# A change to a kernel

A Trainium2 kernel in raw Bass. Each change is traced through the code before it is run; then its result is given, and at the end why.

## The inputs

From the reference program:

~~~python
kernel_name = 'mk_gnn_resnorm_d1_gnn_r32_3bf533'
~~~

The reference program's inputs, by name, type and shape:

~~~text
x: float32 [3125, 128]
src: int32 [100000]
dst: int32 [100000]
edge_type_8: int32 [100000]
node_type_8: int32 [3125]
L0_gnn_Wk: float32 [2, 8, 128, 128]
L0_gnn_Wq: float32 [2, 8, 128, 128]
L0_gnn_Wv: float32 [2, 8, 128, 128]
L0_gnn_Wa: float32 [2, 8, 128, 128]
L0_gnn_pri: float32 [2, 8, 8]
L0_gnn_Watt: float32 [2, 8, 8, 16, 16]
L0_gnn_Wmsg: float32 [2, 8, 8, 16, 16]
L0_gnn_skip: float32 [2, 8]
L0_gnn_ln_g: float32 [2, 128]
L0_gnn_ln_b: float32 [2, 128]
L0_gnn_Wff: float32 [128, 128]
L0_gnn_bff: float32 [128]
~~~

## The kernel

This version passes the check below. Parts that the changes do not touch are left out, as marked.

~~~python
from contextlib import ExitStack, contextmanager
import numpy as np
import concourse.bass as bass
from concourse import mybir
F32 = mybir.dt.float32
BF16 = mybir.dt.bfloat16
I32 = mybir.dt.int32
ALU = mybir.AluOpType
ACT = mybir.ActivationFunctionType
AX = mybir.AxisListType
ds = bass.ds
P = 128
NODES, HID = 3125, 128
EDGES = 100000
HEADS, HS = 8, 16
TYPES, RELS, LAYERS = 8, 8, 2
EPS = 1e-5
NP = 125
NT = NODES // NP
BT = 5
NBATCH = NT // BT
BN = BT * NP
KEY_CUT = 3 * NP
EP = 125
EC = EDGES // EP
EB = 4
BLOCKS = EDGES // EB
ROW_TILES = 4
GR = ROW_TILES * P
GROUPS = -(-(BLOCKS + NODES) // GR)
ROWS = GROUPS * GR
TILES = ROWS // P
SLOTS = ROW_TILES * EB
RC = ROWS // P
HALF = TILES // 2
# ... lines 36 to 45 stand in the diff
FLOOR = -1e29
RESET = -1e31
class Steps:
    def __init__(self, engine, sem):
        self.engine, self.sem, self.count, self.steps = engine, sem, 0, 0
    def step(self, instruction):
        instruction.then_inc(self.sem, 1)
        self.count = self.count + 1
        self.steps += 1
    def wait(self):
        self.engine.wait_ge(self.sem, self.count)
    def chained(self, instruction):
        self.step(instruction)
        self.wait()
# ... lines 60 to 66 left out
        self.count = start + trips * steps_each
START, DMA_START = 1, 16
class Arena:
    def __init__(self, whole):
        self.whole, self.used = whole, 0
    def take(self, shape, dt=F32, rows=P):
        count = int(np.prod(shape))
        words = -(-count * (2 if dt == BF16 else 4) // 64) * 16
        ap = self.whole[0:rows, self.used:self.used + words]
        self.used += words
        if dt != F32:
            ap = ap.bitcast(dt)
        ap = ap[:, 0:count]
        if len(shape) > 1:
            names = "abcd"[:len(shape)]
            ap = ap.rearrange(f"p ({' '.join(names)}) -> p {' '.join(names)}", **dict(zip(names, shape)))
        return ap
def build(nc, x, src, dst, etype, ntype, Wk, Wq, Wv, Wa, pri, Watt, Wmsg, skip, ln_g, ln_b, Wff, bff, out):
    ctx = ExitStack()
    with ctx:
        def sb(name, shape, dt=F32):
            return ctx.enter_context(nc.sbuf_tensor(name, shape, dt))
        def sem(name):
            return ctx.enter_context(nc.semaphore(name))
# ... lines 91 to 97 stand in the diff
        row_node_int = dram("row_node_int", [ROWS], I32)
        query_table = dram("query_table", [NODES + P, HID])
        line_table = dram("line_table", [NODES * RELS, LINE])
        row_table = dram("row_table", [ROWS, OUT_LINE])
# ... lines 102 to 114 stand in the diff
        alpha_part = sb("alpha_part", [NP, NT])
        alpha = sb("alpha", [NP, NT])
        type_col = sb("type_col", [NP, NT], I32)
        type_col_f = sb("type_col_f", [NP, NT])
        skip_sig = sb("skip_sig", [P, TYPES])
# ... lines 120 to 126 left out
        info = sb("info", [NP, NT, 4], I32)
        block_of = sb("block_of", [P, TILES], I32)
        node_of = sb("node_of", [P, TILES])
        tile_base = sb("tile_base", [P, TILES])
        codes = sb("codes", [P, TILES * EB], I32)
        limit = sb("limit", [P, TILES * EB])
        first_nodes = sb("first_nodes", [1, TILES], I32)
# ... lines 134 to 138 left out
        scratch = sb("scratch", [P, 1600])
        area = sb("area", [P, 12288])
        lines_arena = Arena(lines[:, :, :, :].rearrange("p a b c -> p (a b c)"))
        scratch_arena = Arena(scratch[:, :])
        area_arena = Arena(area[:, :])
# ... lines 144 to 160 stand in the diff
        held = lines_arena.take([2, RC])
        row_out = lines_arena.take([3, RC])
        node_int = lines_arena.take([RC], I32)
        last_col = lines_arena.take([2])
        last_row = lines_arena.take([P + 1], F32, 2)
        prior_row = lines_arena.take([P], F32, 2)
        prior_col = lines_arena.take([2])
        tile_rows = lines_arena.take([2, 2, P], F32, HALF)
        base_row = lines_arena.take([TILES], F32, 1)
        block_idx = [lines_arena.take([PART], I32) for _ in range(2)]
        block_in = [lines_arena.take([PART, 2 * EB], I32) for _ in range(2)]
        slot_ok = [lines_arena.take([PART, EB]) for _ in range(2)]
        last_idx = sb("last_idx", [NP, BT], I32)
        table_rows = [area_arena.take([RELS, LINE], F32, NP) for _ in range(BT)]
        query_out = area_arena.take([BT, HID], F32, NP)
        area_arena.used = 0
# ... lines 177 to 186 left out
        area_arena.used = 0
        slot_idx = [sb(f"slot_idx{u}", [P, SLOTS], I32) for u in range(2)]
        window = [area_arena.take([ROW_TILES, HID]) for _ in range(2)]
        row_info = [area_arena.take([2, GR]) for _ in range(2)]
        spread = area_arena.take([ROW_TILES, P])
        score = [area_arena.take([ROW_TILES, EB, HEADS]) for _ in range(2)]
        row_max = [area_arena.take([ROW_TILES, HEADS]) for _ in range(2)]
        row_den = [area_arena.take([ROW_TILES, HEADS]) for _ in range(2)]
        prob = [area_arena.take([ROW_TILES, EB, HEADS]) for _ in range(2)]
        max_wide = area_arena.take([ROW_TILES, HEADS, HS])
        den_wide = area_arena.take([ROW_TILES, HEADS, HS])
        run_max = [area_arena.take([GR + 1]) for _ in range(2)]
        factor = area_arena.take([2, GR])
        scaled = area_arena.take([2, GR])
        run_sum = [area_arena.take([2, GR]) for _ in range(2)]
        out_rows = [sb(f"out_rows{u}", [P, ROW_TILES, OUT_LINE]) for u in range(2)]
        ps = ctx.enter_context(nc.psum_tensor("ps", [P, 8, 512], F32))
        s_const = sem("const_ready")
        s_turns = sem("gather_turns")
        s_edges_in = sem("edges_in")
        s_weights_in = sem("weights_in")
        s_small_in = sem("small_in")
        s_late_in = sem("output_weights_in")
        s_emb_in = sem("emb_in")
        s_dve = sem("vector_steps")
# ... lines 212 to 220 stand in the diff
        s_info_dram = sem("node_info_out")
        s_info_in = sem("node_info_in")
        s_zeros = sem("zeros_ready")
        s_zero_out = sem("markers_zeroed")
        s_marks_out = sem("markers_out")
        s_marks_in = sem("markers_in")
        s_idx_vec = sem("index_vector")
# ... lines 228 to 233 left out
        s_blk_used = [sem(f"blocks_used{u}") for u in range(2)]
        s_rel = sem("relation_matrices_ready")
        s_et = sem("embedding_transposed")
        s_etc = sem("embedding_copied")
        s_mask = sem("masked_ready")
# ... lines 239 to 241 left out
        s_q = sem("queries_ready")
        s_qc = sem("queries_copied")
        s_q_out = sem("queries_out")
        s_tk = sem("key_lines_ready")
        s_tv = sem("value_lines_ready")
        s_tkc = sem("key_lines_copied")
        s_tvc = sem("value_lines_copied")
# ... lines 249 to 255 left out
        s_rq = sem("row_queries_ready")
        s_prod = sem("products_ready")
# ... lines 258 to 267 left out
        s_half_used = [sem(f"values_summed{k}") for k in range(2)]
        s_mt = sem("maximum_transposed")
        s_ut = sem("row_totals_transposed")
        s_run = sem("running_maximum_ready")
        s_grow = sem("growth_started")
        s_fac_in = sem("factor_exponents_ready")
        s_fac = sem("factors_ready")
        s_scaled = sem("totals_scaled")
        s_sums = sem("running_sums_ready")
        s_back = sem("rows_transposed_back")
        s_row = sem("rows_copied")
# ... lines 279 to 281 left out
        s_ag = sem("aggregates_ready")
        s_at = sem("aggregates_transposed")
        s_atc = sem("aggregates_copied")
        s_am = sem("masked_aggregates_ready")
        s_y = sem("outputs_ready")
        s_yu = sem("outputs_used")
        s_hu = sem("head_used")
# ... lines 289 to 292 left out
        s_emb = sem("embedding_ready")
# ... lines 294 to 296 left out
        s_htc = sem("head_copied")
        s_hy = sem("head_ready")
        s_xa = sem("input_again")
        s_var2 = sem("final_variance_ready")
# ... lines 301 to 307 stand in the diff
        def part_uses(u):
# ... lines 309 to 315 stand in the diff
            for t, a in ((dst_i, dst), (src_i, src), (ety_i, etype)):
                sp.dma_start(t, a.rearrange("(p c) -> p c", p=EP)).then_inc(s_edges_in, 16)
            sp.dma_start(emb[:, :, :], x.rearrange("(t p) d -> p t d", p=NP)).then_inc(s_emb_in, 16)
            type_int = masked[:, :, :].rearrange("p a b -> p (a b)")[:, 0:NODES].bitcast(I32)
            for t, a in ((type_int, ntype.partition_broadcast(P)),
                         (type_col[:, :], ntype.rearrange("(t p) -> p t", p=NP)),
                         (wff[:, :], Wff), (bff_row[:, :], bff.partition_broadcast(P))):
                with nc.allow_non_contiguous_dma("types of the nodes"):
                    sp.dma_start(t, a).then_inc(s_small_in, 16)
            def node_weights(l):
                for k, w in enumerate((Wk, Wv, Wq)):
                    sp.dma_start(weights[:, :, k, :], w[l].rearrange("t i o -> i t o")).then_inc(s_weights_in, 16)
                sp.wait_ge(s_rel, 1)
                for h in range(HEADS):
                    part = slice(h * HS, (h + 1) * HS)
                    for k, w in enumerate((Watt, Wmsg)):
                        sp.dma_start(rel_mats[part, k, :, part], w[l, h].rearrange("r i o -> i r o")).then_inc(s_weights_in, 16)
                    sp.dma_start(pri_scale[part, :], pri[l, h].partition_broadcast(HS)).then_inc(s_weights_in, 16)
            def output_weights(l):
                if l > 0:
                    sp.wait_ge(s_emb, START + NBATCH * l)
# ... lines 337 to 342 left out
            sp.wait_ge(s_zeros, 1)
            sp.dma_start(query_table[NODES:NODES + P, :], zeros[:, :]).then_inc(s_pad_out, 16)
            sp.wait_ge(s_blocks_ready, 2)
            sp.dma_start(block_lines.rearrange("(p b) c -> p b c", p=EP), blk).then_inc(s_blocks_out, 16)
# ... lines 347 to 356 stand in the diff
            sp.dma_start(row_node.rearrange("k (p r) -> p k r", p=P), row_out[:, 0:2, :]).then_inc(s_rows_out, 16)
            sp.dma_start(row_block.rearrange("(p r) -> p r", p=P), row_out[:, 2, :]).then_inc(s_rows_out, 16)
            sp.dma_start(row_node_int.rearrange("(p r) -> p r", p=P), node_int).then_inc(s_rows_out, 16)
            sp.wait_ge(s_rows_out, 48)
            sp.dma_start(tile_rows[:, 0, :, :], row_node[0].rearrange("(k q p) -> q k p", k=2, p=P)).then_inc(s_rows_in, 16)
            sp.dma_start(tile_rows[:, 1, :, :], row_block.rearrange("(k q p) -> q k p", k=2, p=P)).then_inc(s_rows_in, 16)
            with nc.allow_non_contiguous_dma("first rows of the tiles"):
                sp.dma_start(base_row, row_node[0:1, :].rearrange("o (t p) -> o t p", p=P)[:, :, 0]).then_inc(s_rows_in, 16)
                sp.dma_start(first_nodes[:, :], row_node_int.rearrange("(o t p) -> o t p", o=1, p=P)[:, :, 0]).then_inc(s_rows_in, 16)
            def node_stores(l):
                with sp.Fori(0, NBATCH) as b:
                    for j in range(BT):
                        sp.wait_ge(s_tkc, START + (l * NBATCH + b) * BT + (j + 1))
                        sp.wait_ge(s_tvc, START + (l * NBATCH + b) * BT + (j + 1))
                        sp.dma_start(line_table.rearrange("(t p r) c -> t p (r c)", p=NP, r=RELS)[ds(b * BT + j, 1)].rearrange("o p c -> p (o c)"),
                                     table_rows[j].rearrange("p r c -> p (r c)")).then_inc(s_t_out[j], 16)
                    sp.wait_ge(s_qc, START + l * NBATCH + b + 1)
                    sp.dma_start(query_table[0:NODES, :].rearrange("(t p) d -> p t d", p=NP)[:, ds(b * BT, BT), :],
                                 query_out).then_inc(s_q_out, 16)
            def edge_loads(l, g, half, u, first):
                if not first:
                    sp.wait_ge(s_prod, START + l * GROUPS + g - 1)
                sp.dma_start(slot_idx[u][:, :], codes[:, ds(g * SLOTS, SLOTS)]).then_inc(s_idx_in[u], 16)
                if not first:
                    sp.wait_ge(s_rq, START + l * GROUPS + g - 1)
                    sp.wait_ge(s_fac_in, START + l * GROUPS + g - 1)
                for t in range(ROW_TILES):
                    node = sp.value_load(first_nodes[0:1, ds(g * ROW_TILES + t, 1)], min_val=0, max_val=NODES - 1)
                    sp.dma_start(window[u][:, t, :], query_table[ds(node, P), :]).then_inc(s_win_in[u], 16)
                sp.dma_start(row_info[u], row_node.rearrange("k (g r) -> g k r", r=GR)[ds(g, 1)].rearrange("o k r -> (o k) r").partition_broadcast(P)).then_inc(s_ri_in[u], 16)
            for l in range(LAYERS):
# ... lines 388 to 392 left out
                if l == 0:
                    sp.wait_ge(s_rows_in, 16 * BLK_LOADS)
                    for u in range(2):
                        sp.wait_ge(s_blk_used[u], START + NBATCH)
# ... lines 397 to 404 left out
            with sp.Fori(0, NBATCH) as b:
                sp.wait_ge(s_res, START + b)
                sp.wait_ge(s_lr_in, 16 * BT * (NBATCH * (LAYERS - 1) + b + 1))
                sp.dma_start(x_again, x.rearrange("(t p) d -> p t d", p=NP)[:, ds(b * BT, BT), :]).then_inc(s_xa, 16)
                sp.wait_ge(s_res, START + b + 1)
                sp.dma_start(out.rearrange("(t p) d -> p t d", p=NP)[:, ds(b * BT, BT), :], result).then_inc(s_out, 16)
            sp.wait_ge(s_out, DMA_START + 16 * NBATCH)
        @block.gpsimd
        def _(pool):
            own = Steps(pool, s_pool)
            def turn_counted():
                pool.sem_inc(s_turns, 1)
# ... lines 417 to 442 stand in the diff
                for u in range(2):
                    pool.wait_ge(s_blk_used[u], START + b)
                    pool.tensor_copy(block_idx[u], block_of[:, ds((2 * b + u) * PART, PART)]).then_inc(s_blk_idx[u], 1)
                    pool.wait_ge(s_blk_idx[u], b + 1)
                    turn_counted()
                    for t in range(PART):
                        pool.indirect_dma_start(out=block_in[u][:, t, :], out_offset=None, in_=block_lines,
                                                in_offset=bass.IndirectOffsetOnAxis(ap=block_idx[u][:, t:t + 1], axis=0)
                                                ).then_inc(s_blk_in[u], 16)
            def gathers(l, g, half, u, first):
                pool.wait_ge(s_idx_in[u], 16 * (l * part_uses(u) + half + 1))
                for k in range(SLOTS):
                    if k in (0, SLOTS // 2):
                        if not first:
                            pool.wait_ge(s_half_used[k * 2 // SLOTS], START + l * GROUPS + g - 1)
                        turn_counted()
                    pool.indirect_dma_start(out=lines[:, u, k, :], out_offset=None, in_=line_table,
                                            in_offset=bass.IndirectOffsetOnAxis(ap=slot_idx[u][:, k:k + 1], axis=0)
                                            ).then_inc(s_kv_in[u], 16)
            for l in range(LAYERS):
                for j in range(BT):
                    pool.wait_ge(s_t_out[j], DMA_START + 16 * NBATCH * (l + 1))
                gathers(l, 0, 0, 0, True)
                with pool.Fori(0, PAIRS) as i:
                    gathers(l, 1 + 2 * i, i, 1, False)
                    gathers(l, 2 + 2 * i, i + 1, 0, False)
                for u in range(2):
                    pool.wait_ge(s_row_out[u], DMA_START + 16 * (l + 1) * part_uses(u))
                with pool.Fori(0, NBATCH) as b:
                    pool.wait_ge(s_ag, START + l * NBATCH + b)
                    pool.tensor_copy(last_idx[:, :], info[:, ds(b * BT, BT), 3]).then_inc(s_li, 1)
                    pool.wait_ge(s_li, l * NBATCH + b + 1)
                    turn_counted()
                    for j in range(BT):
                        pool.indirect_dma_start(out=last_rows[:, j, :], out_offset=None, in_=row_table,
                                                in_offset=bass.IndirectOffsetOnAxis(ap=last_idx[:, j:j + 1], axis=0)
                                                ).then_inc(s_lr_in, 16)
        @block.tensor
        def _(pe):
            def bank(k, rows, a, b):
                return ps[0:rows, k, a:b]
# ... lines 484 to 512 stand in the diff
                mm.then_inc(ready, 1)
            def node_stage(l):
                pe.wait_ge(s_rel, l + 2)
                pe.wait_ge(s_weights_in, 16 * NODE_LOADS * (l + 1))
                if l == 0:
                    pe.wait_ge(s_block_of, 3)
                def batch_transposed(b):
                    n = l * NBATCH + b
                    pe.wait_ge(s_etc, START + n)
                    pe.wait_ge(s_cur, n + 1)
                    transposed(current, s_et)
                def turn(b, more):
                    n = l * NBATCH + b
                    pe.wait_ge(s_mask, START + n + 1)
                    pe.wait_ge(s_tkc, START + n * BT)
                    pe.wait_ge(s_tvc, START + n * BT)
                    for k in range(2):
                        for part, (lo, hi) in enumerate(((0, KEY_CUT), (KEY_CUT, BN))):
                            for t in range(TYPES):
                                mm = pe.matmul(bank(2 + 2 * k + part, P, 0, hi - lo), weights[:, t, k, :], masked[:, t, lo:hi],
                                               start=(t == 0), stop=(t == TYPES - 1))
                        mm.then_inc(s_kt, 1)
                    pe.wait_ge(s_qc, START + n)
                    for j in range(BT):
                        for t in range(TYPES):
                            mm = pe.matmul(wide(6, NP, j * HID, (j + 1) * HID), masked[:, t, j * NP:(j + 1) * NP], weights[:, t, 2, :],
                                           start=(t == 0), stop=(t == TYPES - 1))
                    mm.then_inc(s_q, 1)
# ... lines 541 to 543 left out
                    for j in range(BT):
                        for k, (ready, copied) in enumerate(((s_tk, s_tkc), (s_tv, s_tvc))):
                            pe.wait_ge(copied, START + n * BT + j)
                            for half in range(2):
                                mm = pe.matmul(bank(2 + 2 * k + half, NP, 0, 512), kv_t[:, k, j * NP:(j + 1) * NP],
                                               rel_mats[:, k, half * 4:half * 4 + 4, :].rearrange("p r d -> p (r d)"), start=True, stop=True)
                            mm.then_inc(ready, 1)
# ... lines 551 to 554 left out
            def row_queries(l, g, half, u):
                pe.wait_ge(s_win_in[u], 16 * ROW_TILES * (l * part_uses(u) + half + 1))
                pe.wait_ge(s_spread, l * GROUPS + g + 1)
                pe.wait_ge(s_prod, START + l * GROUPS + g)
                for t in range(ROW_TILES):
                    mm = pe.matmul(bank(0, P, t * P, (t + 1) * P), spread[:, t, :], window[u][:, t, :], start=True, stop=True)
                mm.then_inc(s_rq, 1)
            def transposes(l, g, u, first):
# ... lines 563 to 566 left out
                for t in range(ROW_TILES):
                    mm = pe.transpose(bank(5, P, t * P, (t + 1) * P), max_wide[:, t, :, :].rearrange("p h c -> p (h c)"), ident[:, :])
# ... lines 569 to 571 left out
                for half in range(2):
                    pe.wait_ge(s_pv, 2 * G + half + 1)
                    for t in range(half * ROW_TILES // 2, (half + 1) * ROW_TILES // 2):
                        for k in range(EB):
                            mm = pe.matmul(bank(1 + 2 * u, P, t * P, (t + 1) * P), lines[:, u, t * EB + k, HID:LINE], ident[:, :],
# ... lines 577 to 579 left out
                for t in range(ROW_TILES):
                    mm = pe.transpose(bank(2 + 2 * u, P, t * P, (t + 1) * P), den_wide[:, t, :, :].rearrange("p h c -> p (h c)"), ident[:, :])
                mm.then_inc(s_ut, 1)
            def back(l, g, u, first):
# ... lines 584 to 589 left out
                for t in range(ROW_TILES):
                    mm = pe.matmul(bank(7, P, t * HEADS, (t + 1) * HEADS), run_sum[u][:, 1, t * P:(t + 1) * P], head_pick[:, :], start=True, stop=True)
# ... lines 592 to 665 left out
        def _(act):
# ... lines 667 to 755 left out
            def output_stage(l):
# ... lines 757 to 759 left out
                def aggregates(b):
                    n = l * NBATCH + b
                    act.wait_ge(s_at, START + n + 1)
                    act.wait_ge(s_am, START + n)
                    copied_wide(emb_t[:, :].rearrange("p (t c) -> p t c", t=BT), 0, P, NP, s_atc)
                def gates(b):
                    n = l * NBATCH + b
                    act.wait_ge(s_y, n + 1)
                    act.wait_ge(s_yu, START + n)
                    act.activation(gate, ps[0:NP, 2:4, :].rearrange("p a c -> p (a c)")[:, 0:BT * HID].rearrange("p (t c) -> p t c", t=BT),
                                   ACT.Sigmoid).then_inc(s_ye, 1)
                def head_copied(b):
                    act.wait_ge(s_ht, b + 1)
                    act.wait_ge(s_hy, START + b)
# ... lines 774 to 801 left out
        @block.vector
        def _(dve):
            own = Steps(dve, s_dve)
            chained = own.chained
            def blocks4(ap):
# ... lines 807 to 818 stand in the diff
            dve.wait_ge(s_small_in, 64)
# ... lines 820 to 859 stand in the diff
                own.step(dve.tensor_tensor_scan(held[:, k, :], mark[:, k, :], mark[:, k, :], 0.0, ALU.max, ALU.max))
            own.wait()
# ... lines 862 to 868 stand in the diff
            for k in range(2):
                own.step(dve.tensor_scalar(held[:, k, :], held[:, k, :], prior_col[:, k:k + 1], None, ALU.max))
            own.wait()
            dve.tensor_scalar(row_out[:, 0, :], held[:, 0, :], -1.0, None, ALU.add).then_inc(s_rows_ready, 1)
            dve.tensor_scalar(row_out[:, 1, :], mark[:, 0, :], 0.0, RESET, ALU.is_gt, ALU.mult).then_inc(s_rows_ready, 1)
            chained(dve.tensor_tensor(row_out[:, 2, :], row_iota[:, :], held[:, 1, :], ALU.subtract))
            dve.tensor_scalar(row_out[:, 2, :], row_out[:, 2, :], float(BLOCKS - 1), None, ALU.min).then_inc(s_rows_ready, 1)
            dve.tensor_copy(node_int, row_out[:, 0, :]).then_inc(s_rows_ready, 1)
            dve.wait_ge(s_pe_idx, 6)
            dve.tensor_copy(block_of[:, :], ps[:, 5, 0:TILES]).then_inc(s_block_of, 1)
            dve.tensor_copy(node_of[:, :], ps[:, 4, 0:TILES]).then_inc(s_block_of, 1)
            dve.tensor_scalar(tile_base[:, :], ps[:, 6, 0:TILES], part_index[:, 0:1], None, ALU.add).then_inc(s_block_of, 1)
            dve.wait_ge(s_block_of, 3)
            def masks(b, types=range(TYPES)):
                for t in types:
                    ins = dve.scalar_tensor_tensor(out=masked[:, t, :], in0=type_row[:, ds(b * BN, BN)], scalar=float(t),
                                                   in1=emb_t[:, :], op0=ALU.is_equal, op1=ALU.mult)
                return ins
            def slot_part(b, u):
# ... lines 888 to 890 left out
                dve.wait_ge(s_blk_used[u], START + b)
                dve.tensor_copy(codes[:, slots].rearrange("p (t k) -> p t k", k=EB), block_in[u][:, :, 0:EB])
                chained(dve.tensor_tensor(slot_ok[u], block_in[u][:, :, EB:2 * EB], node_of[:, tiles].unsqueeze(2).broadcast_to([P, PART, EB]), ALU.is_equal))
                dve.tensor_scalar(limit[:, slots], slot_ok[u].rearrange("p t k -> p (t k)"), 2 * OFF, -OFF, ALU.mult, ALU.add).then_inc(s_blk_used[u], 1)
            def node_stage(l):
                dve.wait_ge(s_weights_in, 16 * NODE_LOADS * (l + 1))
                chained(dve.tensor_scalar(pri_scale[:, :], pri_scale[:, :], float(HS) ** -0.5, None, ALU.mult))
                dve.tensor_tensor(rel_mats[:, 0, :, :], rel_mats[:, 0, :, :],
                                  pri_scale[:, :].unsqueeze(2).broadcast_to([P, RELS, HID]), ALU.mult).then_inc(s_rel, 1)
                def turn(b, more):
                    n = l * NBATCH + b
                    if more:
                        dve.wait_ge(s_etc, START + n + 2)
                        dve.wait_ge(s_q, START + n + 1)
                    for j in range(BT):
                        if more and 2 * j < TYPES:
                            ins = masks(b + 1, (2 * j, 2 * j + 1))
                            if 2 * j + 2 == TYPES:
                                ins.then_inc(s_mask, 1)
                        dve.wait_ge(s_tv, START + n * BT + j + 1)
                        dve.wait_ge(s_t_out[j], DMA_START + 16 * n)
                        dve.tensor_copy(table_rows[j][:, :, HID:LINE], ps[0:NP, 4:6, :].rearrange("p a (r d) -> p (a r) d", d=HID)).then_inc(s_tvc, 1)
# ... lines 913 to 915 left out
                dve.wait_ge(s_etc, START + l * NBATCH + 1)
# ... lines 917 to 921 left out
            def spreads(l, g, half, u):
# ... lines 923 to 925 left out
                for t in range(ROW_TILES):
                    ins = dve.tensor_scalar(spread[:, t, :], row_info[u][:, 0, t * P:(t + 1) * P],
# ... lines 928 to 1112 left out
~~~

## The check

Each version is built for the chip and then run in the instruction-level simulator with its race detector on. The run must end, and the outputs must be finite and agree with the reference within bounds. A version can fail by a data race, a semaphore race, a deadlock, NaN or inf, wrong values, a read of memory that it has not written, or a refusal by the build. The simulator fills memory that was never written with NaN and refuses most reads of bytes that still belong to an earlier tile. The race detector takes semaphore waits and drains, with what follows from them, as order. Queue order serves between TensorE's matmuls and transposes, except in the row-tile case below; on another engine it does not order a compute instruction's write after an earlier compute instruction's read, whatever the distance. It also counts as data races, when nothing orders them, two engines on one PSUM bank and 32-partition quadrant, reads included; two matmuls from different row tiles of one tiling mode into one bank and quadrant; and two Pool instructions in which different Q7 cores both read or both write the same 16 partitions, the cores being counted from each operand's start partition. A wait on an engine's compute instruction covers its earlier compute instructions. Most reads of SBUF or PSUM bytes last written under another tensor's name are refused, padding included.

## Change 1, to the kernel above

~~~diff
--- before.py
+++ after.py
@@ -36,10 +36,11 @@
 PAIRS = (GROUPS - 1) // 2
 assert GROUPS % 2 == 1 and TILES % (2 * NBATCH) == 0
 PART = TILES // (2 * NBATCH)
-LO = 64
-HI = -(-NODES // LO)
-CHUNK = 50
-CHUNK_PAIRS = EC // CHUNK // 2
+CHUNK = 32
+CHUNKS = EDGES // CHUNK
+SAMPLES = EC // CHUNK
+ST = -(-NODES // P)
+assert EC % CHUNK == 0 and SAMPLES <= P
 LINE = 2 * HID
 OUT_LINE = HID + HEADS
 OFF = 1e30
@@ -91,7 +92,7 @@
         def dram(name, shape, dt=F32):
             return nc.dram_tensor(name, shape, dt, kind="Internal").ap()
         block_lines = dram("block_lines", [BLOCKS, 2 * EB], I32)
-        node_info = dram("node_info", [HI * LO, 4], I32)
+        node_info = dram("node_info", [ST * P, 4], I32)
         markers = dram("markers", [ROWS, 2], I32)
         row_node = dram("row_node", [2, ROWS])
         row_block = dram("row_block", [ROWS])
@@ -102,13 +103,16 @@
         ident = sb("ident", [P, P])
         zeros = sb("zeros", [P, P])
         primer = sb("primer", [1, BT + 4, 16])
-        before = sb("before", [HI, HI])
+        before = sb("before", [P, P])
+        next_one = sb("next_one", [P, P])
+        wrap_one = sb("wrap_one", [P, P])
+        ones = sb("ones", [P, P])
         head_pick = sb("head_pick", [P, HEADS])
         part_index = sb("part_index", [P, 1])
-        ones_row = sb("ones_row", [1, P])
-        iota_hi = sb("iota_hi", [P, HI], BF16)
-        iota_lo = sb("iota_lo", [P, LO], BF16)
-        node_iota = sb("node_iota", [HI, LO])
+        ones_bf = sb("ones_bf", [P, P], BF16)
+        iota_hi = sb("iota_hi", [P, ST], BF16)
+        iota_lo = sb("iota_lo", [P, P], BF16)
+        node_iota = sb("node_iota", [P, ST])
         row_iota = sb("row_iota", [P, RC])
         emb = sb("emb", [NP, NT, HID])
         type_row = sb("type_row", [P, NODES])
@@ -144,17 +148,20 @@
         dst_i = lines_arena.take([EC], I32, EP)
         src_i = lines_arena.take([EC], I32, EP)
         ety_i = lines_arena.take([EC], I32, EP)
-        dst_hi_i = scratch_arena.take([EC], I32, EP)
         blk = lines_arena.take([EC // EB, 2 * EB], I32, EP)
-        onehot_lo = [lines_arena.take([CHUNK, LO], BF16, EP) for _ in range(2)]
-        dst_hi = scratch_arena.take([EC], BF16, EP)
-        dst_lo = scratch_arena.take([EC], BF16, EP)
-        onehot_hi = [area_arena.take([CHUNK, HI], BF16, EP) for _ in range(2)]
+        digits_i = scratch_arena.take([2, SAMPLES], I32, EP)
+        digits = scratch_arena.take([2, SAMPLES], BF16, EP)
+        hi_here = scratch_arena.take([SAMPLES, ST], BF16, EP)
+        hi_above = scratch_arena.take([SAMPLES, ST], BF16, EP)
+        lo_above = area_arena.take([SAMPLES, P], BF16, EP)
+        chunk_dst = area_arena.take([ST, CHUNK], I32)
+        starts_later = area_arena.take([ST, CHUNK])
         area_arena.used = 0
-        counts = sb("counts", [HI, 10, LO])
-        counts_int = sb("counts_int", [HI, 3, LO], I32)
-        info_pack = sb("info_pack", [HI, LO, 4], I32)
-        tot = sb("tot", [HI, 2])
+        counts = sb("counts", [P, 10, ST])
+        counts_int = sb("counts_int", [P, 2, ST], I32)
+        start_of = sb("start_of", [P, ST + 1])
+        chunk_i = sb("chunk_i", [P, ST], I32)
+        info_pack = sb("info_pack", [P, ST, 4], I32)
         lines_arena.used = 0
         mark_i = lines_arena.take([RC, 2], I32)
         mark = lines_arena.take([2, RC])
@@ -212,9 +219,9 @@
         s_act = sem("scalar_steps")
         s_pool = sem("pool_steps")
         s_pe_idx = sem("index_products")
-        s_dst_split = sem("destinations_split")
-        s_hot = [sem(f"onehots_ready{u}") for u in range(2)]
-        s_hist = [sem(f"histogram_chunk{u}") for u in range(2)]
+        s_hot = sem("sample_onehots_ready")
+        s_chunk = sem("chunk_indices_ready")
+        s_chunk_in = sem("chunks_in")
         s_blocks_ready = sem("block_lines_ready")
         s_blocks_out = sem("block_lines_out")
         s_info_ready = sem("node_info_ready")
@@ -301,7 +308,7 @@
         s_sd2 = sem("final_deviation_ready")
         s_res = sem("result_ready")
         s_out = sem("result_out")
-        N_CONST = 10
+        N_CONST = 12
         BLK_LOADS = 4
         NODE_LOADS = 3 + 3 * HEADS
         block = ctx.enter_context(nc.Block())
@@ -309,7 +316,7 @@
             return PAIRS + 1 if u == 0 else PAIRS
         @block.sync
         def _(sp):
-            for s in (*s_half_used, *s_hist, *s_blk_used, s_etc, s_tkc, s_tvc, s_qc, s_mask, s_tk, s_tv, s_et, s_q, s_rq, s_fac_in, s_ut, s_scaled, s_back, s_row, s_res, s_ag, s_emb, s_sums, s_prod, s_mt, s_at, s_atc, s_am, s_yu, s_hu, s_htc, s_hy):
+            for s in (*s_half_used, *s_blk_used, s_etc, s_tkc, s_tvc, s_qc, s_mask, s_tk, s_tv, s_et, s_q, s_rq, s_fac_in, s_ut, s_scaled, s_back, s_row, s_res, s_ag, s_emb, s_sums, s_prod, s_mt, s_at, s_atc, s_am, s_yu, s_hu, s_htc, s_hy):
                 sp.sem_inc(s, START)
             for k, s in enumerate((*s_t_out, s_q_out, *s_row_out, s_out)):
                 sp.dma_start(primer[:, k, :], x[0:1, 0:16]).then_inc(s, DMA_START)
@@ -347,10 +354,10 @@
             sp.dma_start(markers.rearrange("(p k r) c -> p k (r c)", p=P, k=4),
                          zeros[:, 0:RC // 2].bitcast(I32).unsqueeze(1).broadcast_to([P, 4, RC // 2])).then_inc(s_zero_out, 16)
             sp.wait_ge(s_info_ready, 4)
-            sp.dma_start(node_info.rearrange("(p c) k -> p c k", p=HI), info_pack[:, :, :]).then_inc(s_info_dram, 16)
+            sp.dma_start(node_info.rearrange("(t p) k -> p t k", p=P), info_pack[:, :, :]).then_inc(s_info_dram, 16)
             sp.wait_ge(s_info_dram, 16)
             sp.dma_start(info[:, :, :], node_info[0:NODES, :].rearrange("(t p) k -> p t k", p=NP)).then_inc(s_info_in, 16)
-            sp.wait_ge(s_marks_out, 16 * NT)
+            sp.wait_ge(s_marks_out, 16 * ST)
             sp.wait_ge(s_blocks_out, 16)
             sp.dma_start(mark_i, markers.rearrange("(p r) c -> p r c", p=P)).then_inc(s_marks_in, 16)
             sp.wait_ge(s_rows_ready, 4)
@@ -417,26 +424,34 @@
             def const(instruction):
                 instruction.then_inc(s_const, 1)
             pool.iota(ident[:, :], [[1, P]], base=0, channel_multiplier=-1, allow_small_or_imprecise_dtypes=True).then_inc(s_pool, 1)
-            pool.iota(before[:, :], [[1, HI]], base=0, channel_multiplier=-1, allow_small_or_imprecise_dtypes=True).then_inc(s_pool, 1)
+            pool.iota(before[:, :], [[1, P]], base=0, channel_multiplier=-1, allow_small_or_imprecise_dtypes=True).then_inc(s_pool, 1)
             pool.memset(head_pick[:, :], 0.0).then_inc(s_pool, 1)
             own.count = 3
             own.wait()
-            const(pool.iota(iota_hi[:, :], [[1, HI]], base=0, channel_multiplier=0, allow_small_or_imprecise_dtypes=True))
-            const(pool.iota(iota_lo[:, :], [[1, LO]], base=0, channel_multiplier=0, allow_small_or_imprecise_dtypes=True))
+            const(pool.tensor_scalar(next_one[:, :], before[:, :], -1.0, None, ALU.is_equal))
+            const(pool.tensor_scalar(wrap_one[:, :], before[:, :], float(P - 1), None, ALU.is_equal))
+            pool.wait_ge(s_const, 2)
+            const(pool.iota(iota_hi[:, :], [[1, ST]], base=0, channel_multiplier=0, allow_small_or_imprecise_dtypes=True))
+            const(pool.iota(iota_lo[:, :], [[1, P]], base=0, channel_multiplier=0, allow_small_or_imprecise_dtypes=True))
             const(pool.tensor_scalar(ident[:, :], ident[:, :], 0.0, None, ALU.is_equal))
             const(pool.tensor_scalar(before[:, :], before[:, :], 0.0, None, ALU.is_gt))
             const(pool.affine_select(out=head_pick[:, :], in_=head_pick[:, :], compare_op=ALU.not_equal, fill=1.0,
                                      base=0, pattern=[[-HS, HEADS]], channel_multiplier=1))
             const(pool.iota(part_index[:, :], [[0, 1]], base=0, channel_multiplier=1, allow_small_or_imprecise_dtypes=True))
-            const(pool.memset(ones_row[:, :], 1.0))
-            const(pool.iota(node_iota[:, :], [[1, LO]], base=1, channel_multiplier=LO, allow_small_or_imprecise_dtypes=True))
+            const(pool.memset(ones[:, :], 1.0))
+            const(pool.memset(ones_bf[:, :], 1.0))
+            const(pool.iota(node_iota[:, :], [[P, ST]], base=0, channel_multiplier=1, allow_small_or_imprecise_dtypes=True))
             const(pool.iota(row_iota[:, :], [[1, RC]], base=0, channel_multiplier=RC, allow_small_or_imprecise_dtypes=True))
-            const(pool.memset(tot[:, :], 0.0))
-            pool.wait_ge(s_info_in, 16)
+            pool.wait_ge(s_chunk, 1)
+            for t in range(ST):
+                pool.indirect_dma_start(out=chunk_dst[:, t, :], out_offset=None, in_=dst.rearrange("(c e) -> c e", e=CHUNK),
+                                        in_offset=bass.IndirectOffsetOnAxis(ap=chunk_i[:, t:t + 1], axis=0)).then_inc(s_chunk_in, 16)
+            pool.wait_ge(s_info_ready, 4)
             pool.wait_ge(s_zero_out, 16)
-            for t in range(NT):
-                pool.indirect_dma_start(out=markers, out_offset=bass.IndirectOffsetOnAxis(ap=info[:, t, 0:1], axis=0),
-                                        in_=info[:, t, 1:3], in_offset=None).then_inc(s_marks_out, 16)
+            for t in range(ST):
+                n = min(P, NODES - t * P)
+                pool.indirect_dma_start(out=markers, out_offset=bass.IndirectOffsetOnAxis(ap=info_pack[0:n, t, 0:1], axis=0),
+                                        in_=info_pack[0:n, t, 1:3], in_offset=None).then_inc(s_marks_out, 16)
             pool.wait_ge(s_blocks_out, 16)
             pool.wait_ge(s_block_of, 2)
             with pool.Fori(0, NBATCH) as b:
@@ -484,29 +499,26 @@
             def wide(k, rows, a, b):
                 return bank(k + a // 512, rows, a % 512, (b - 1) % 512 + 1)
             pe.wait_ge(s_const, N_CONST)
-            pe.wait_ge(s_zeros, 1)
-            onehot_zero = zeros[0:EP, :].bitcast(BF16)
-            pe.matmul(bank(0, HI, 0, LO), onehot_zero[:, 0:HI], onehot_zero[:, 0:LO], start=True, stop=False, skip_group_check=True)
-            with pe.Fori(0, CHUNK_PAIRS) as i:
-                for u in range(2):
-                    pe.wait_ge(s_hot[u], i + 1)
-                    for c in range(CHUNK):
-                        mm = pe.matmul(bank(0, HI, 0, LO), onehot_hi[u][:, c, :], onehot_lo[u][:, c, :],
-                                       start=False, stop=False, skip_group_check=True)
-                    mm.then_inc(s_hist[u], 1)
-            pe.matmul(bank(0, HI, 0, LO), onehot_zero[:, 0:HI], onehot_zero[:, 0:LO], start=False, stop=True, skip_group_check=True).then_inc(s_pe_idx, 1)
-            for k in range(2):
-                pe.wait_ge(s_idx_vec, k + 1)
-                pe.matmul(bank(1, HI, k, k + 1), before[:, :], tot[:, k:k + 1], start=True, stop=True).then_inc(s_pe_idx, 1)
+            pe.wait_ge(s_hot, 1)
+            for j in range(SAMPLES):
+                pe.matmul(bank(0, P, 0, ST), ones_bf[0:EP, :], hi_above[:, j, :], start=(j == 0), stop=False)
+                mm = pe.matmul(bank(0, P, 0, ST), lo_above[:, j, :], hi_here[:, j, :], start=False, stop=(j == SAMPLES - 1))
+            mm.then_inc(s_pe_idx, 1)
+            pe.wait_ge(s_idx_vec, 1)
+            pe.matmul(bank(1, P, 0, ST), next_one[:, :], start_of[:, 0:ST], start=True, stop=False)
+            pe.matmul(bank(1, P, 0, ST), wrap_one[:, :], start_of[:, 1:ST + 1], start=False, stop=True).then_inc(s_pe_idx, 1)
+            pe.wait_ge(s_idx_vec, 2)
+            pe.matmul(bank(2, P, 0, ST), before[:, :], counts[:, 7, :], start=True, stop=True)
+            pe.matmul(bank(2, P, ST, 2 * ST), ones[:, :], counts[:, 7, :], start=True, stop=True).then_inc(s_pe_idx, 1)
             pe.wait_ge(s_idx_vec, 3)
-            pe.transpose(bank(2, 2, 0, P), last_col, ident[:, :]).then_inc(s_pe_idx, 1)
+            pe.transpose(bank(0, 2, 0, P), last_col, ident[:, :]).then_inc(s_pe_idx, 1)
             pe.wait_ge(s_idx_vec, 4)
             pe.transpose(bank(3, P, 0, 2), prior_row, ident[0:2, 0:2]).then_inc(s_pe_idx, 1)
             pe.wait_ge(s_rows_in, 16 * BLK_LOADS)
             for k in range(2):
                 for h in range(2):
                     mm = pe.transpose(bank(4 + k, P, h * HALF, (h + 1) * HALF), tile_rows[:, k, h, :], ident[0:HALF, 0:HALF])
-            pe.matmul(bank(6, P, 0, TILES), ones_row[:, :], base_row, start=True, stop=True).then_inc(s_pe_idx, 1)
+            pe.matmul(bank(6, P, 0, TILES), ones[0:1, :], base_row, start=True, stop=True).then_inc(s_pe_idx, 1)
             def transposed(source, ready):
                 for j in range(BT):
                     mm = pe.transpose(wide(0, P, j * P, j * P + NP), source[:, j, :], ident[0:NP, 0:NP])
@@ -807,12 +819,24 @@
                 return ap.rearrange("p (b k) -> p b k", k=EB)
             dve.memset(zeros[:, :], 0.0).then_inc(s_zeros, 1)
             dve.memset(rel_mats[:, :, :, :], 0.0).then_inc(s_rel, 1)
+            dve.wait_ge(s_edges_in, 16)
+            samples = dst_i.rearrange("p (j e) -> p j e", e=CHUNK)[:, :, 0]
+            own.step(dve.tensor_single_scalar(digits_i[:, 0, :], samples, P.bit_length() - 1, ALU.logical_shift_right))
+            own.step(dve.tensor_single_scalar(digits_i[:, 1, :], samples, P - 1, ALU.bitwise_and))
+            own.wait()
+            chained(dve.tensor_copy(digits, digits_i))
+            dve.wait_ge(s_const, N_CONST)
+            def against(out, k, iota, n, op):
+                return dve.tensor_tensor(out, iota[0:EP, :].unsqueeze(1).broadcast_to([EP, SAMPLES, n]),
+                                         digits[:, k, :].unsqueeze(2).broadcast_to([EP, SAMPLES, n]), op)
+            against(lo_above, 1, iota_lo, P, ALU.is_gt)
+            against(hi_here, 0, iota_hi, ST, ALU.is_equal)
+            against(hi_above, 0, iota_hi, ST, ALU.is_gt).then_inc(s_hot, 1)
+            chunk, later, end, first_block, last_block, some, span, rows, ahead, row_start = (counts[:, k, :] for k in range(10))
+            dve.wait_ge(s_pe_idx, 1)
+            chained(dve.tensor_scalar(chunk, ps[:, 0, 0:ST], -1.0, 0.0, ALU.add, ALU.max))
+            dve.tensor_copy(chunk_i[:, :], chunk).then_inc(s_chunk, 1)
             dve.wait_ge(s_edges_in, 48)
-            chained(dve.tensor_single_scalar(dst_hi_i, dst_i, 6, ALU.logical_shift_right))
-            dve.tensor_copy(dst_hi, dst_hi_i).then_inc(s_dst_split, 1)
-            dve.wait_ge(s_dst_split, 1)
-            chained(dve.tensor_single_scalar(dst_hi_i, dst_i, LO - 1, ALU.bitwise_and))
-            dve.tensor_copy(dst_lo, dst_hi_i).then_inc(s_dst_split, 1)
             dve.scalar_tensor_tensor(out=blk[:, :, 0:EB], in0=blocks4(src_i), scalar=float(RELS), in1=blocks4(ety_i),
                                      op0=ALU.mult, op1=ALU.add).then_inc(s_blocks_ready, 1)
             dve.tensor_copy(blk[:, :, EB:2 * EB], blocks4(dst_i)).then_inc(s_blocks_ready, 1)
@@ -820,40 +844,31 @@
             type_int = masked[:, :, :].rearrange("p a b -> p (a b)")[:, 0:NODES].bitcast(I32)
             chained(dve.tensor_copy(type_row[:, :], type_int))
             chained(dve.tensor_copy(type_col_f[:, :], type_col[:, :]))
-            dve.wait_ge(s_const, N_CONST)
-            dve.wait_ge(s_dst_split, 2)
-            with dve.Fori(0, CHUNK_PAIRS) as i:
-                for u in range(2):
-                    dve.wait_ge(s_hist[u], START + i)
-                    for digits, iota, hot, n in ((dst_hi, iota_hi, onehot_hi[u], HI), (dst_lo, iota_lo, onehot_lo[u], LO)):
-                        ins = dve.tensor_tensor(hot, digits[:, ds((2 * i + u) * CHUNK, CHUNK)].unsqueeze(2).broadcast_to([EP, CHUNK, n]),
-                                                iota[0:EP, :].unsqueeze(1).broadcast_to([EP, CHUNK, n]), ALU.is_equal)
-                    ins.then_inc(s_hot[u], 1)
-            count, incl, end, start, first_block, last_block, some, rows, rows_incl, row_end = (counts[:, k, :] for k in range(10))
-            dve.wait_ge(s_pe_idx, 1)
-            chained(dve.tensor_copy(count, ps[0:HI, 0, 0:LO]))
-            chained(dve.tensor_tensor_scan(incl, count, count, 0.0, ALU.add, ALU.max))
-            dve.tensor_copy(tot[:, 0:1], incl[:, LO - 1:LO]).then_inc(s_idx_vec, 1)
+            dve.wait_ge(s_chunk_in, 16 * ST)
+            chained(dve.tensor_tensor(starts_later, node_iota[:, :].unsqueeze(2).broadcast_to([P, ST, CHUNK]), chunk_dst, ALU.is_gt))
+            own.step(dve.memset(start_of[:, ST:ST + 1], float(EDGES)))
+            chained(dve.tensor_reduce(later, starts_later, AX.X, ALU.add))
+            dve.scalar_tensor_tensor(out=start_of[:, 0:ST], in0=chunk, scalar=float(CHUNK), in1=later, op0=ALU.mult, op1=ALU.add).then_inc(s_idx_vec, 1)
+            dve.wait_ge(s_idx_vec, 1)
+            own.step(dve.tensor_copy(counts_int[:, 0, :], start_of[:, 0:ST]))
             dve.wait_ge(s_pe_idx, 2)
-            chained(dve.tensor_scalar(end, incl, ps[0:HI, 1, 0:1], None, ALU.add))
-            chained(dve.tensor_tensor(start, end, count, ALU.subtract))
-            chained(dve.tensor_copy(counts_int[:, 0, :], start))
-            chained(dve.tensor_scalar(counts_int[:, 1, :], end, -1.0, None, ALU.add))
+            chained(dve.tensor_copy(end, ps[:, 1, 0:ST]))
+            own.step(dve.tensor_scalar(counts_int[:, 1, :], end, -1.0, None, ALU.add))
+            chained(dve.tensor_tensor(some, end, start_of[:, 0:ST], ALU.is_gt))
             chained(dve.tensor_single_scalar(counts_int[:, 0:2, :], counts_int[:, 0:2, :], EB.bit_length() - 1, ALU.arith_shift_right))
-            chained(dve.tensor_copy(counts[:, 4:6, :], counts_int[:, 0:2, :]))
-            chained(dve.tensor_single_scalar(some, count, 0.0, ALU.is_gt))
-            chained(dve.tensor_tensor(rows, last_block, first_block, ALU.subtract))
-            chained(dve.tensor_tensor(rows, rows, some, ALU.mult))
-            chained(dve.tensor_scalar(rows, rows, 1.0, None, ALU.add))
-            chained(dve.tensor_tensor_scan(rows_incl, rows, rows, 0.0, ALU.add, ALU.max))
-            dve.tensor_copy(tot[:, 1:2], rows_incl[:, LO - 1:LO]).then_inc(s_idx_vec, 1)
+            chained(dve.tensor_copy(counts[:, 3:5, :], counts_int[:, 0:2, :]))
+            chained(dve.tensor_tensor(span, last_block, first_block, ALU.subtract))
+            chained(dve.tensor_tensor(span, span, some, ALU.mult))
+            dve.tensor_scalar(rows, span, 1.0, None, ALU.add).then_inc(s_idx_vec, 1)
             dve.wait_ge(s_pe_idx, 3)
-            chained(dve.tensor_scalar(row_end, rows_incl, ps[0:HI, 1, 1:2], -1.0, ALU.add, ALU.add))
-            chained(dve.tensor_tensor(start, row_end, rows, ALU.subtract))
-            chained(dve.tensor_scalar(start, start, 1.0, None, ALU.add))
-            chained(dve.tensor_tensor(end, start, first_block, ALU.subtract))
-            for k, values in enumerate((start, node_iota[:, :], end, row_end)):
-                dve.tensor_copy(info_pack[:, :, k], values).then_inc(s_info_ready, 1)
+            chained(dve.tensor_copy(later, ps[:, 2, ST:2 * ST]))
+            chained(dve.tensor_tensor_scan(ahead, later, later, 0.0, ALU.add, ALU.max))
+            chained(dve.tensor_tensor(ahead, ahead, later, ALU.subtract))
+            chained(dve.tensor_tensor(row_start, ahead, ps[:, 2, 0:ST], ALU.add))
+            dve.tensor_copy(info_pack[:, :, 0], row_start).then_inc(s_info_ready, 1)
+            dve.tensor_scalar(info_pack[:, :, 1], node_iota[:, :], 1.0, None, ALU.add).then_inc(s_info_ready, 1)
+            dve.tensor_tensor(info_pack[:, :, 2], row_start, first_block, ALU.subtract).then_inc(s_info_ready, 1)
+            dve.tensor_tensor(info_pack[:, :, 3], row_start, span, ALU.add).then_inc(s_info_ready, 1)
             dve.wait_ge(s_marks_in, 16)
             chained(dve.tensor_copy(mark, mark_i.rearrange("p r c -> p c r")))
             for k in range(2):
@@ -862,7 +877,7 @@
             dve.tensor_copy(last_col, held[:, :, RC - 1]).then_inc(s_idx_vec, 1)
             chained(dve.memset(last_row, 0.0))
             dve.wait_ge(s_pe_idx, 4)
-            chained(dve.tensor_copy(last_row[:, 1:P + 1], ps[0:2, 2, 0:P]))
+            chained(dve.tensor_copy(last_row[:, 1:P + 1], ps[0:2, 0, 0:P]))
             dve.tensor_tensor_scan(prior_row, last_row[:, 0:P], last_row[:, 0:P], 0.0, ALU.max, ALU.max).then_inc(s_idx_vec, 1)
             dve.wait_ge(s_pe_idx, 5)
             chained(dve.tensor_copy(prior_col, ps[:, 3, 0:2]))
~~~

### Trace

1. The hunks, in order.
- Constants: CHUNK = 32, SAMPLES = 800 // 32 = 25, ST = 25; LO, HI and CHUNK_PAIRS go.
- `node_info` becomes [3200, 4].
- New or reshaped SBUF constants: `before` [P, P], `next_one`, `wrap_one`, `ones`, `ones_bf`, `iota_hi` [P, 25], `iota_lo` [P, 128], `node_iota` [P, 25].
- Arenas: `digits_i`, `digits`, `hi_here`, `hi_above` in `scratch`; `lo_above`, `chunk_dst`, `starts_later` in `area`; new `start_of`, `chunk_i`; `counts`, `info_pack` reshaped.
- Semaphores: `s_hot` single, `s_chunk`, `s_chunk_in` new; `s_dst_split`, `s_hist` removed; N_CONST = 12.
- SP: new `node_info` layout; `s_marks_out` awaited at 16 * ST.
- Pool: new constants, 25 gathers into `chunk_dst`, marker scatter from `info_pack`.
- PE: histogram replaced by matmuls into banks 0, 1, 2; the `last_col` transpose moves to bank 0.
- DVE: `dve.wait_ge(s_edges_in, 16)`, samples, comparisons, new index arithmetic; `last_row` reads bank 0.

2. The new wait on `s_edges_in`. The SP writes three loads in a row:
`for t, a in ((dst_i, dst), (src_i, src), (ety_i, etype)): sp.dma_start(t, ...).then_inc(s_edges_in, 16)`.
No SP wait stands between them, so all three are in flight together on one semaphore, which ends at 48. The old DVE code waited only `dve.wait_ge(s_edges_in, 48)`. The new code adds `dve.wait_ge(s_edges_in, 16)` and then reads `dst_i` through `samples`. Does 16 mean that `dst_i` has landed? The Trainium skill, "DMA: Bandwidth & Descriptors", states that completion is not in issue order per issuing engine, and that with several DMAs in flight on one semaphore a later DMA's increments can fill the count before the earlier has landed. It also states that an HWDGE transfer on k engines gets 16 − k increments from the sequencer at once. With 125 partitions the largest divisor up to 16 is 5, so each load posts 11 without waiting for data; two issues give 22 ≥ 16 with nothing landed. Even counted as whole increments of 16, the value 16 can come from the `dst`, `src` or `etype` load. The wait can be met by different increments, and the shift and the bitwise_and on `samples` follow it directly. Before it the DVE has only two memsets, so it is the engine's first wait.

3. Pool constants. Increments of `s_const`: next_one, wrap_one, iota_hi, iota_lo, ident, before, head_pick, part_index, ones, ones_bf, node_iota, row_iota: 12, equal to N_CONST. `before` is read by two `tensor_scalar` and then overwritten in place; `pool.wait_ge(s_const, 2)` stands between, and at that point only those two instructions have been issued with an increment, so 2 is unambiguous. The iota of `before` is covered by `own.wait()` at 3. The bf16 iotas hold values up to 127, exact in bf16.

4. Arena space. `scratch` holds 1600 words. `digits_i`: 200 bytes, rounded to 64 words. `digits`: 100 bytes, 32 words. `hi_here` and `hi_above`: 1250 bytes, 320 words each. Total 736. In `area`: `lo_above` 6400 bytes = 1600 words, `chunk_dst` 800, `starts_later` 800, total 3200 of 12288. SBUF growth is about four 512-byte rows plus `ones_bf`, while `counts` shrinks from 2560 to 1000 bytes; the whole total cannot be formed from the printed lines.

5. Sample count in bank 0. `dve.tensor_copy(digits, digits_i)` follows `own.wait()` and is chained. The three `against` calls write separate regions, and `s_hot` rides on the last, which covers the earlier two. PE waits `s_hot` ≥ 1, runs 50 matmuls of shape [125, 128] by [125, 25], `start` only on the first, and increments `s_pe_idx` to 1. For node n = 128t + p the sum counts samples with high digit below t, plus those with high digit t and low digit below p: samples below n. DVE waits `s_pe_idx` ≥ 1 before reading `ps[:, 0, 0:ST]`. `chunk` = max(count − 1, 0), at most 3124, inside the 3125 rows of `dst.rearrange("(c e) -> c e", e=CHUNK)`.

6. Gathers. `chunk_i` is written with `then_inc(s_chunk, 1)`; Pool waits for 1. All 25 gathers increment `s_chunk_in`, and the DVE waits for the full 16 * 25 = 400, so this count admits one meaning. `start_of` = 32 · chunk + the number of entries below n; for the padding nodes 3125 to 3199 this gives 3124 · 32 + 32 = 100000. The scheme relies on `dst` being sorted, as the block and row layout does; the input generator is left out.

7. Banks 1 and 2. The memset of `start_of[:, ST:ST + 1]` is stepped and covered by the chained reduce; the `scalar_tensor_tensor` raises `s_idx_vec` to 1. `before` held col − partition, so `next_one[k, m]` is 1 at k = m + 1 and `wrap_one` at k = 0, m = 127: `end[m]` is the next node's start. DVE reads bank 1 after `s_pe_idx` ≥ 2. `rows` is `counts[:, 7, :]`, raising `s_idx_vec` to 2. The second bank 2 matmul has `start=True`, which clears bits and not data per the Trainium skill, "PSUM — Partial Sum Buffer"; columns 0:25 keep their values and are read after `s_pe_idx` ≥ 3. The overwrite of `later` follows waits that cover its read at `s_idx_vec` 1.

8. Bank 0 reuse. The `last_col` transpose waits `s_idx_vec` ≥ 3, incremented by a DVE instruction later than the read of `ps[:, 0, 0:ST]`, so it is ordered. Its increment makes `s_pe_idx` 4, matching `dve.wait_ge(s_pe_idx, 4)`; 5 and 6 follow as before.

9. Markers. Four writes raise `s_info_ready` to 4; SP and Pool both wait for 4 and only read `info_pack`. The scatter uses n = 128 for t = 0 to 23 and 3125 − 3072 = 53 for t = 24; 25 DMAs give 400 = 16 * ST. The removed `pool.wait_ge(s_info_in, 16)` also covered the later Pool read of `info[:, ds(b * BT, BT), 3]`. SP issues that load before `mark_i` without a printed wait on it; whether another wait on `s_info_in` exists lies in left-out lines. Such a fault would come only after layer 0's edge stage. The removed `pe.wait_ge(s_zeros, 1)` served `onehot_zero`, which is gone.

10. Weighing. Steps 3 to 8 close on printed lines. Step 9 leaves a possible late race on `info`. Step 2 is certain on every schedule and comes first: `dve.wait_ge(s_edges_in, 16)` waits for a third of a count fed by three unordered DMAs. The unordered read of `dst_i` follows from it, but the ambiguous wait is met before that read. The forecast is a semaphore race on `s_edges_in`, with a data race on `dst_i` the second most likely report.

Verdict before the run: it fails with a semaphore race (chance of passing: 5 in 100).

### Result

The version failed with a semaphore race.

~~~text
SemaphoreRace: DVE (I-3879) waits for semaphore $102 edges_in >= 16, which can be met by SP (I-93) (incremented it to 16) and also by SP (I-95) (incremented it to 48): on hardware the wait may pass after either.
~~~

## Trying a fix

Step 2 found this. DVE (I-3879) is the wait `edges_in >= 16`; SP (I-93) and SP (I-95) are the first and third edge loads, reaching 16 and 48. The `dst` load needs its own semaphore. Step 9's dropped `s_info_in` wait is restored before Pool reads `info`.

~~~diff
--- before.py
+++ after.py
@@ -211,4 +211,5 @@
         s_const = sem("const_ready")
         s_turns = sem("gather_turns")
+        s_dst_in = sem("destinations_in")
         s_edges_in = sem("edges_in")
         s_weights_in = sem("weights_in")
@@ -321,6 +322,6 @@
             for k, s in enumerate((*s_t_out, s_q_out, *s_row_out, s_out)):
                 sp.dma_start(primer[:, k, :], x[0:1, 0:16]).then_inc(s, DMA_START)
-            for t, a in ((dst_i, dst), (src_i, src), (ety_i, etype)):
-                sp.dma_start(t, a.rearrange("(p c) -> p c", p=EP)).then_inc(s_edges_in, 16)
+            for t, a, s in ((dst_i, dst, s_dst_in), (src_i, src, s_edges_in), (ety_i, etype, s_edges_in)):
+                sp.dma_start(t, a.rearrange("(p c) -> p c", p=EP)).then_inc(s, 16)
             sp.dma_start(emb[:, :, :], x.rearrange("(t p) d -> p t d", p=NP)).then_inc(s_emb_in, 16)
             type_int = masked[:, :, :].rearrange("p a b -> p (a b)")[:, 0:NODES].bitcast(I32)
@@ -454,4 +455,5 @@
                                         in_=info_pack[0:n, t, 1:3], in_offset=None).then_inc(s_marks_out, 16)
             pool.wait_ge(s_blocks_out, 16)
+            pool.wait_ge(s_info_in, 16)
             pool.wait_ge(s_block_of, 2)
             with pool.Fori(0, NBATCH) as b:
@@ -820,5 +822,5 @@
             dve.memset(zeros[:, :], 0.0).then_inc(s_zeros, 1)
             dve.memset(rel_mats[:, :, :, :], 0.0).then_inc(s_rel, 1)
-            dve.wait_ge(s_edges_in, 16)
+            dve.wait_ge(s_dst_in, 16)
             samples = dst_i.rearrange("p (j e) -> p j e", e=CHUNK)[:, :, 0]
             own.step(dve.tensor_single_scalar(digits_i[:, 0, :], samples, P.bit_length() - 1, ALU.logical_shift_right))
@@ -837,5 +839,5 @@
             chained(dve.tensor_scalar(chunk, ps[:, 0, 0:ST], -1.0, 0.0, ALU.add, ALU.max))
             dve.tensor_copy(chunk_i[:, :], chunk).then_inc(s_chunk, 1)
-            dve.wait_ge(s_edges_in, 48)
+            dve.wait_ge(s_edges_in, 32)
             dve.scalar_tensor_tensor(out=blk[:, :, 0:EB], in0=blocks4(src_i), scalar=float(RELS), in1=blocks4(ety_i),
                                      op0=ALU.mult, op1=ALU.add).then_inc(s_blocks_ready, 1)
~~~

`s_dst_in` gets exactly 16 from one load, and `s_edges_in` gets 32 from the other two, so each wait has one meaning and the samples still start before the later loads land. The added Pool wait cannot block, since SP issues the `info` load before waiting for the markers. Risks are a left-out wait for 48 on `s_edges_in`, the semaphore and SBUF totals, and a later fault never reached. The printed index arithmetic recounts correctly, so a pass is likelier. Chance of passing: 80 in 100.

The patched version passed the check.

The pass confirms the separate `s_dst_in` count; the patched version was not run on a chip. The patch cures the fault and keeps the early sample reads. The patch was not run without the added `pool.wait_ge(s_info_in, 16)`, so neither its need nor the step 9 race is proven. It could stand later, ahead of the `tensor_copy` from `info`, instead of holding the block gathers too.

## Why change 1 failed

A wait below the full total of a semaphore that several unordered DMAs feed does not say whose bytes landed. The Trainium skill, "DMA: Bandwidth & Descriptors", gives the rule: DMAs from one engine need not complete in issue order. Before the change the printed wait asked for the full total, which has one meaning. A chip would be harmed: the shift and the bitwise_and can read `dst_i` before it lands (not run on a chip).

The trace in hindsight. Step 2 decided it; 11 per load, 22 after two and 48 in total recount correctly.

Step 4 overcounts with "about four 512-byte rows": `ones` replaces the 512-byte `ones_row` and `before` grows from 196 to 512, so those four add 1340 bytes, not 2048.

Step 9 rested on left-out lines for the Pool read of `info`. The patched version adds `pool.wait_ge(s_info_in, 16)` before that read; whether the version without it races there is not run. Step 6 rested on the unseen generator for sorted `dst`, and step 4 could not form the SBUF total; the patched version's pass, with the same index arithmetic and tensors, settles both for these inputs. Step 10 is therefore false where it says that steps 3 to 8 close on printed lines: steps 4 and 6 each leave a point that those lines do not settle.

To carry over. When a change adds an earlier wait on a DMA semaphore, count the DMAs in flight on it: a wait below their full total does not name one transfer, so the transfer needed early takes a semaphore of its own, or the later ones are issued only after it has landed.
